# A change to a kernel

A Trainium2 kernel in raw Bass. Each change is traced through the code before it is run; then its result is given, and at the end why.

## The inputs

The reference program's inputs, by name, type and shape:

~~~text
x: float32 [16, 512, 256]
adj: float32 [16, 512, 512]
L0_gnn_Wv: float32 [256, 256]
L0_gnn_bv: float32 [256]
L0_gnn_aw: float32 [512, 1]
L0_gnn_ab: float32 [1]
L0_gnn_Wk: float32 [3, 256, 256]
L0_gnn_bk: float32 [3, 256]
L1_gnn_Wq_w: float32 [256, 256]
L1_gnn_Wq_b: float32 [256]
L1_gnn_Wk_w: float32 [256, 256]
L1_gnn_Wk_b: float32 [256]
L1_gnn_Wv_w: float32 [256, 256]
L1_gnn_Wv_b: float32 [256]
~~~

## The kernel

This version passes the check below. Parts that the changes do not touch are left out, as marked.

~~~python
# ... lines 1 to 8 stand in the diff
    ACT = mybir.ActivationFunctionType
    P = 128
    B, N, D = x.shape
    T = N // P
    C = D // P
    E = D + 2
    NEG_SLOPE = 0.2
# ... lines 16 to 19 left out
    ctx = ExitStack()
    with ctx:
        def sb(name, shape, dt=f32):
            return ctx.enter_context(nc.sbuf_tensor(name, shape, dt))
        def sem(name, n=None):
# ... lines 25 to 30 stand in the diff
        w_hi = sb("w_hi", [P, C, 2 * D + E], f32r)
        w_lo = sb("w_lo", [P, C, 2 * D + E], f32r)
        m_hi = sb("m_hi", [P, C, D], f32r)
        m_lo = sb("m_lo", [P, C, D], f32r)
        wv_hi = sb("wv_hi", [P, C, E], f32r)
        wv_lo = sb("wv_lo", [P, C, E], f32r)
        u0_bias = sb("u0_bias", [P, E])
        bv1_row = sb("bv1_row", [P, D])
        g_bias = sb("g_bias", [P, C])
# ... lines 40 to 42 left out
        xt = sb("xt", [P, 2, C, N])
        xt_hi = sb("xt_hi", [P, C, N], f32r)
        xt_lo = sb("xt_lo", [P, C, N], f32r)
        u0 = sb("u0", [P, 2, T, E])
        xw1 = sb("xw1", [P, T, D])
        y2_hi = sb("y2_hi", [P, T, E], f32r)
        y2_lo = sb("y2_lo", [P, T, D], f32r)
        sj_slope = sb("sj_slope", [P, T])
        alpha = sb("alpha", [P, T, N])
        e2 = sb("e2", [P, 2, N])
        alpha_hi = sb("alpha_hi", [P, 2, T, N], f32r)
        alpha_lo = sb("alpha_lo", [P, 2, T, N], f32r)
        y1 = sb("y1", [P, 2, D])
        y1_hi = sb("y1_hi", [P, T, D], f32r)
        y1_lo = sb("y1_lo", [P, T, D], f32r)
        sum0 = sb("sum0", [P, T])
        inv0 = sb("inv0", [P, T])
        h = sb("h", [P, 2, D])
        x1 = sb("x1", [P, T, D])
        x1_bv = sb("x1_bv", [P, T, D])
        x1t_hi = sb("x1t_hi", [P, C, N], f32r)
        x1t_lo = sb("x1t_lo", [P, C, N], f32r)
        g_hi = sb("g_hi", [P, C, N], f32r)
        g_lo = sb("g_lo", [P, C, N], f32r)
        v_hi = sb("v_hi", [P, T, E], f32r)
        v_lo = sb("v_lo", [P, T, D], f32r)
        gamma = sb("gamma", [P, T])
        p_hi = sb("p_hi", [P, T, N], f32r)
        p_lo = sb("p_lo", [P, T, N], f32r)
# ... lines 72 to 84 left out
        out_sb = shared[:, 2048:3072].rearrange("p (t d) -> p t d", t=T)
        p_full = shared[:, 3072:5120].rearrange("p (t n) -> p t n", t=T)
        w_raw = shared[:, 0:2 * (2 * D + E)].rearrange("p (c n) -> p c n", c=C)
        at = 2 * (2 * D + E)
        def stage(n):
            nonlocal at
# ... lines 91 to 97 stand in the diff
        bv0_row = stage(D)
        bq_b = stage(D)
# ... lines 100 to 110 stand in the diff
        XW12 = [ps[6], ps[1], ps[3], ps[4]]
        XW0S = [ps[0], ps[2], ps[7], ps[5]]
        SI = ps[7]
        TY1 = [ps[6], ps[0], ps[1], ps[2]]
        PV = [ps[3], ps[6], ps[4], ps[5]]
# ... lines 116 to 128 stand in the diff
        scores_done, x1t_done = sem("scores_done"), sem("x1t_done")
        g_done, v_done = sem("g_done"), sem("v_done")
        xw1_ready, y2_hi_ready, y1_hi_ready = sem("xw1_ready"), sem("y2_hi_ready"), sem("y1_hi_ready")
        exps_ready, x1_ready, out_ready = sem("exps_ready"), sem("x1_ready"), sem("out_ready")
        p_exp_ready, p_hi_ready = sem("p_exp_ready"), sem("p_hi_ready")
        x1t_hi_ready, g_hi_ready, v_hi_ready = sem("x1t_hi_ready"), sem("g_hi_ready"), sem("v_hi_ready")
        u0_ready, y2_lo_ready, sj_slope_ready = sem("u0_ready"), sem("y2_lo_ready"), sem("sj_slope_ready")
        sum0_ready, inv0_ready = sem("sum0_ready"), sem("inv0_ready")
        y1_ready, y1_lo_ready = sem("y1_ready"), sem("y1_lo_ready")
        max_ready, alpha_ready = sem("max_ready"), sem("alpha_ready")
        p_ready, p_lo_ready = sem("p_ready"), sem("p_lo_ready")
# ... lines 140 to 143 left out
        xt_hi_ready, xt_lo_ready = sem("xt_hi_ready"), sem("xt_lo_ready")
        alpha_hi_ready, alpha_lo_ready = sem("alpha_hi_ready"), sem("alpha_lo_ready")
# ... lines 146 to 148 left out
        passed = sem("passed")
        block = ctx.enter_context(nc.Block())
        class Step:
# ... lines 152 to 157 left out
            def tile(self, k, t):
                n = T * (self.it + k) + t + 1
                if self.pair is None:
                    return n
                return self.value(n, lambda: self.pair * (2 * T) + n)
            def chunk(self, k, c):
                return self.tile(k, (c + 1) * (T // 2) - 1)
            def done(self, k):
                return self.tile(k, T - 1)
            def loads(self, k):
                n = 16 * ((self.it + k) // 2 + 1)
                if self.pair is None:
                    return n
                return self.value(("loads", n), lambda: self.pair * 16 + n)
            def stores(self, k):
                n = 16 * (self.it + k + 1)
                if self.pair is None:
                    return n
# ... lines 176 to 181 stand in the diff
                return self.it + k if self.pair is None else self.pair * 2 + (self.it + k)
        def steps(eng, step, first):
            for it in range(first, FIRST_LOOPED):
                step(Step(eng, None, it, {}))
            with eng.Fori(1, PAIRS + 1) as pair:
                values = {}
                step(Step(eng, pair, 0, values))
                step(Step(eng, pair, 1, values))
            for it in range(LAST_LOOPED + 1, B + 1):
                step(Step(eng, None, it, {}))
# ... lines 192 to 199 stand in the diff
                sp.dma_start(dst, src).then_inc(semaphore, 16)
            def load_xt(slot, graph):
                load(xt[:, slot, :, :], x_t[graph].rearrange("(p c) n -> p c n", c=C), xt_loaded[slot])
            def load_x(slot, graph):
                load(x_sb[:, slot, :, :], x[graph].rearrange("(p t) d -> p t d", t=T), x_loaded[slot])
# ... lines 205 to 208 left out
            load(w_raw[:, :, D:2 * D], w0_all[2].rearrange("(p c) n -> p c n", c=C), w12_loaded)
            load(wv0_raw, wv0.rearrange("(p c) n -> p c n", c=C), wa_loaded)
            load(aw_row, aw.to_broadcast([P, 2 * D]), wa_loaded)
            load(bv0_row, bv0.to_broadcast([P, D]), wa_loaded)
            load(ab_col, ab.to_broadcast([P, 1]), wa_loaded)
# ... lines 214 to 222 stand in the diff
            load(bq_b, bq_row.to_broadcast([P, D]), w1_loaded)
            load(bk_b, bk_row.to_broadcast([P, D]), w1_loaded)
            load(bv1_row[:, :], bv1.to_broadcast([P, D]), w1_loaded)
            load_x(0, 0)
            load_adj(1, 1)
            load_x(1, 1)
            def step(at):
                if at.live(0) and at.live(2):
                    wait(sp, xt_lo_ready, at.done(0))
# ... lines 232 to 238 stand in the diff
                if at.live(0) and at.live(2):
# ... lines 240 to 246 stand in the diff
                for n, (stationary, moving) in enumerate(terms):
                    width = moving.shape[-1]
                    last = pe.matmul(dst[:, 0:width], stationary, moving,
                                     start=(n == 0), stop=(n == len(terms) - 1))
                return last
            def nodes(t):
                return slice(t * P, (t + 1) * P)
            def scores(at):
                wait(pe, g_lo_ready, at.done(0))
                for t in range(T):
                    if t == T - 1:
                        wait(pe, v_lo_ready, at.done(0))
                    product(SCORES[t], [
# ... lines 260 to 292 stand in the diff
                        last0s.then_inc(w0s_done, 1)
            def si_rows(at):
                wait(pe, u0_ready, at.done(2))
                for t in range(T):
                    column = u0[:, at.slot(2), t, D + 1:D + 2]
# ... lines 298 to 322 stand in the diff
                    for t in range(T):
# ... lines 324 to 329 stand in the diff
                        if cc == 0 and c == 1 and at.live(0):
                            wait(pe, r2_ready, at.tile(0, 0))
                        terms = ((m_hi, x1t_hi), (m_hi, x1t_lo), (m_lo, x1t_hi))
                        for n, (s, m) in enumerate(terms):
                            last = pe.matmul(G[c][:, :], s[:, cc, nodes(c)], m[:, cc, :],
                                             start=(cc == 0 and n == 0), stop=(cc == C - 1 and n == 2))
                        if cc == C - 1:
                            last.then_inc(g_done, T // C)
            def v_product(at):
                for t in range(T):
# ... lines 340 to 347 stand in the diff
                        (s[:, c, nodes(t)], m[:, c, :])
# ... lines 349 to 401 stand in the diff
            def step(at):
                s0, s1, s2 = at.slot(0), at.slot(1), at.slot(2)
                def exp_p(t):
                    wait(act, scores_done, at.tile(0, t))
                    wait(act, gamma_ready, at.tile(0, t))
                    wait(act, p_lo_ready, at.tile(-1, t))
                    act.activation(p_full[:, t, :], SCORES[t][:, :], ACT.Exp,
                                   bias=gamma[:, t:t + 1]).then_inc(p_exp_ready, 1)
# ... lines 410 to 423 left out
                if at.live(1):
                    for t in range(T):
                        wait(act, y1_ready, at.tile(1, t))
                        if t == 0:
                            wait(act, ty1_done, at.done(0))
                        act.activation(y1_hi[:, t, :], y1[:, t % 2, :], ACT.Copy).then_inc(y1_hi_ready, 1)
                def xw_tile(t):
# ... lines 431 to 442 stand in the diff
                            wait(act, out_stored, at.stores(-2))
                        if t % 2 == 0:
# ... lines 445 to 452 stand in the diff
                        if t == 0:
                            wait(act, si_done, at.done(2))
                            wait(act, sj_slope_ready, at.done(2))
                        wait(act, alpha_lo_ready, at.tile(1, t))
# ... lines 457 to 461 left out
                        act.activation(e2[:, t % 2, :], SI[:, :], ACT.Exp, scale=NEG_SLOPE,
                                       bias=sj_slope[:, t:t + 1]).then_inc(exps_ready, 1)
                if at.live(0):
                    exps(0)
                if at.live(1):
                    for c in range(C):
                        wait(act, x1t_done, at.chunk(1, c))
                        if c == 0:
                            wait(act, scores_done, at.done(0))
# ... lines 471 to 480 stand in the diff
                                       bias=g_bias[:, c:c + 1]).then_inc(g_hi_ready, T // C)
                    for t in range(T):
                        wait(act, v_done, at.tile(1, t))
                        if t == 0:
                            wait(act, pv_done, at.done(0))
                        act.activation(v_hi[:, t, 0:D], V[t][:, 0:D], ACT.Copy).then_inc(v_hi_ready, 1)
# ... lines 487 to 489 left out
        def _(dve):
            def split_lo(dst, src, hi):
                return dve.tensor_tensor(dst, src, plain(hi), ALU.subtract)
# ... lines 493 to 497 left out
            w12, w0s = slice(0, 2 * D), slice(2 * D, 2 * D + E)
# ... lines 499 to 511 left out
            dve.wait_ge(w0s_split, 1)
            split_lo(w_lo[:, :, w0s], w_raw[:, :, w0s], w_hi[:, :, w0s]).then_inc(w0s_split, 1)
            dve.memset(u0_bias[:, D:E], 0.0).then_inc(setup_step, 1)
            dve.tensor_tensor(zc[:, 2:3], zc[:, 0:1], zc[:, 1:2], ALU.add).then_inc(setup_step, 1)
            dve.wait_ge(setup_step, len(wanted) + 3)
            dve.tensor_tensor(u0_bias[:, D:D + 1], zc[:, 2:3], ab_col, ALU.add).then_inc(setup_step, 1)
            dve.tensor_tensor(u0_bias[:, 0:D], u0_bias[:, 0:D], bk0_rows[:, 2 * D:3 * D], ALU.add).then_inc(setup_step, 1)
            layer0_steps = len(wanted) + 5
            dve.wait_ge(setup_step, layer0_steps)
# ... lines 521 to 537 stand in the diff
                    if at.live(0):
                        wait(dve, p_exp_ready, at.tile(0, t))
                        dve.tensor_tensor(p_full[:, t, :], p_full[:, t, :], adj[:, s0, t, :],
                                          ALU.mult).then_inc(p_ready, 1)
                def p_split(t):
                    if at.live(0):
                        wait(dve, p_hi_ready, at.tile(0, t))
                        split_lo(p_lo[:, t, :], p_full[:, t, :], p_hi[:, t, :]).then_inc(p_lo_ready, 1)
# ... lines 546 to 561 left out
                def y1_tile(t):
                    if at.live(1):
                        y1_sum(t)
                        y1_inv(t)
                        y1_full(t)
# ... lines 567 to 578 left out
                y1_tile(2)
                if at.live(1):
                    y1_split(1)
                y1_tile(3)
# ... lines 583 to 590 stand in the diff
                        dve.tensor_tensor(alpha[:, t, :], alpha[:, t, :], e2[:, t % 2, :], ALU.max).then_inc(max_ready, 1)
                def a_mul(t):
                    if at.live(2):
                        wait(dve, max_ready, at.tile(2, t))
                        if t == 0:
                            wait(dve, adj_loaded[s2], at.loads(2))
                        dve.tensor_tensor(alpha[:, t, :], alpha[:, t, :], adj[:, s2, t, :],
                                          ALU.mult).then_inc(alpha_ready, 1)
                def h_sum(t):
                    if at.live(1):
# ... lines 601 to 607 stand in the diff
                        wait(dve, h_ready, at.tile(1, t))
                        if t == 0:
                            wait(dve, x_loaded[s1], at.loads(1))
                        wait(dve, x1_ready, at.tile(0, t))
                        dve.scalar_tensor_tensor(r[:, t, :], h[:, t % 2, :], 0.0, x_sb[:, s1, t, :],
                                                 ALU.max, ALU.add).then_inc(r_ready, 1)
# ... lines 614 to 661 left out
                residual0(2)
                mean_var0(1)
                h_sum(3)
                stat0(2)
# ... lines 666 to 675 stand in the diff
                inverse1(0)
                residual1(0)
                stat1(0)
                if at.live(0):
# ... lines 680 to 682 left out
                mean_var1(0)
                if at.live(1):
                    for c in range(C):
                        wait(dve, x1t_hi_ready, at.chunk(1, c))
# ... lines 687 to 692 stand in the diff
                a_mul(0)
                mean_var1(1)
                stat1(2)
                a_max(1)
# ... lines 697 to 704 left out
                if at.live(1):
                    for c in range(C):
                        wait(dve, g_hi_ready, at.chunk(1, c))
                        dve.scalar_tensor_tensor(g_lo[:, c, :], G[c][:, :], g_bias[:, c:c + 1], plain(g_hi[:, c, :]),
                                                 ALU.add, ALU.subtract).then_inc(g_lo_ready, T // C)
                a_max(3)
                if at.live(1):
                    for t in range(T):
                        wait(dve, v_hi_ready, at.tile(1, t))
                        dve.tensor_tensor(gamma[:, t:t + 1], V[t][:, D:D + 1], gamma_bias[:, :], ALU.add).then_inc(gamma_ready, 1)
                        split_lo(v_lo[:, t, :], V[t][:, 0:D], v_hi[:, t, 0:D]).then_inc(v_lo_ready, 1)
                        if t == 0:
# ... lines 717 to 739 stand in the diff
            def hi(dst, src):
# ... lines 741 to 746 stand in the diff
            pool.affine_select(out=ident[:, :], in_=ident[:, :], compare_op=ALU.not_equal, fill=1.0, base=0,
                               pattern=[[-1, P]], channel_multiplier=1).then_inc(consts_made, 1)
            def inverse_deviation(at, k, pair, mv, mv_ready, var, var_ready, rstd, rstd_ready, read, tile):
                a, b = 2 * pair, 2 * pair + 2
                wait(pool, mv_ready, at.tile(k, b - 1))
                wait(pool, read, at.tile(k - 1, tile))
                pool.sem_inc(passed, 1)
                pool.tensor_scalar(var[:, a:b], mv[:, a:b, 1:2].rearrange("p t o -> p (t o)"), EPS, None,
                                   ALU.add).then_inc(var_ready, T // 2)
# ... lines 756 to 759 left out
            def layer1_scale(at, pair):
                inverse_deviation(at, -1, pair, mv1, mv1_ready, var1, var1_ready, rstd1, rstd1_ready, out_ready, T - 1)
                wait(pool, rstd1_ready, at.chunk(-1, pair))
                pool.sem_inc(passed, 1)
                for t in range(2 * pair, 2 * pair + 2):
# ... lines 765 to 782 stand in the diff
                pool.sem_inc(passed, 1)
                hi(alpha_hi[:, at.slot(1), t, :], alpha[:, t, :]).then_inc(alpha_hi_ready, 1)
                wait(pool, alpha_hi_ready, at.tile(1, t))
                pool.tensor_tensor(alpha_lo[:, at.slot(1), t, :], alpha[:, t, :], plain(alpha_hi[:, at.slot(1), t, :]),
# ... lines 787 to 803 stand in the diff
                        pool.tensor_tensor(x1_bv[:, t, :], x1[:, t, :], bv1_row[:, :], ALU.add).then_inc(x1_bv_ready, 1)
                if at.live(1):
                    layer0_scale(at, 0)
                    layer0_scale(at, 1)
            steps(pool, step, -2)
def kernel(**inputs):
# ... lines 810 to 815 left out
    B, N, D = x.shape
    x_t = x.reshape(B, 128, N // 128, D).transpose(0, 3, 2, 1).reshape(B, D, N)
    adj_t = adj.reshape(B, 128, N // 128, N).transpose(0, 3, 2, 1).reshape(B, N, N)
    arrays = {
        "x": x, "x_t": x_t, "adj_t": adj_t,
# ... lines 821 to 829 stand in the diff
    nc = _bacc.Bacc("TRN2", target_bir_lowering=False, num_devices=1)
    args = [nc.dram_tensor(k, v.shape, _mybir.dt.from_np(v.dtype), kind="ExternalInput").ap() for k, v in arrays.items()]
    args.append(nc.dram_tensor("out_dram", (B, N, D), _mybir.dt.float32, kind="ExternalOutput").ap())
    gnn_two_layer_kernel(nc, *args)
    r = _run(nc, [arrays], core_ids=[0])
    return r.results[0]["out_dram"]
~~~

## The check

Each version is built for the chip and then run in the instruction-level simulator with its race detector on. The run must end, and the outputs must be finite and agree with the reference within bounds. A version can fail by a data race, a semaphore race, a deadlock, NaN or inf, wrong values, a read of memory that it has not written, or a refusal by the build. The simulator fills memory that was never written with NaN and refuses most reads of bytes that still belong to an earlier tile.

## Change 1, to the kernel above

~~~diff
--- before.py
+++ after.py
@@ -1,8 +1,8 @@
 import concourse.bass as bass
 from concourse import mybir
 from contextlib import ExitStack
-def gnn_two_layer_kernel(nc, x, x_t, adj_t, w0_all, wv0, bv0, aw, ab, bk0, wq, wk, wv_t,
-                         bq_row, bk_row, bq_col, bk_col, bv1, out):
+def gnn_two_layer_kernel(nc, x, x_t, adj_t, w0_all, wv0, bv0, aw, ab, bk0, wq_bq, wk, wv_t,
+                         bq_row, bk_row, bk_col, bv1, out):
     f32 = mybir.dt.float32
     f32r = mybir.dt.float32r
     ALU = mybir.AluOpType
@@ -25,6 +25,8 @@
             if n is None:
                 return ctx.enter_context(nc.semaphore(name))
             return [ctx.enter_context(nc.semaphore(f"{name}_{t}")) for t in range(n)]
+        def plain(ap):
+            return ap.bitcast(f32)
         ident = sb("ident", [P, P])
         minus_half = sb("minus_half", [P, T])
         one_zero = sb("one_zero", [P, T, 2])
@@ -91,7 +93,7 @@
             at += n
             return shared[:, at - n:at]
         wv0_raw = stage(C * D).rearrange("p (c n) -> p c n", c=C)
-        wq_raw = stage(C * D).rearrange("p (c n) -> p c n", c=C)
+        wq_raw = stage(C * (D + 1)).rearrange("p (c n) -> p c n", c=C)
         wk_raw = stage(C * D).rearrange("p (c n) -> p c n", c=C)
         wvt_raw = stage(C * E).rearrange("p (c n) -> p c n", c=C)
         aw_row = stage(2 * D)
@@ -100,11 +102,11 @@
         bk_b = stage(D)
         ab_col = stage(1)
         zc = stage(4)
-        bq_c = stage(C)
         bk_c = stage(C)
         assert at <= 5 * T * D
         bk0_rows = x1_bv[:, :, :].rearrange("p t d -> p (t d)")[:, 0:3 * D]
         dots = p_hi[:, :, :].rearrange("p t n -> p (t n)").rearrange("p (s d) -> p s d", d=D)
+        m_raw = x1_bv[:, :, :].rearrange("p t d -> p (t d)")[:, 0:C * (D + 1)].rearrange("p (c n) -> p c n", c=C)
         ps = [ctx.enter_context(nc.psum_tensor(f"bank{i}", [P, N], f32)) for i in range(8)]
         SCORES = [ps[0], ps[1], ps[2], ps[7]]
         TY2 = [ps[3], ps[4], ps[5], ps[7]]
@@ -116,13 +118,20 @@
         X1T = [ps[0], ps[1]]
         G = [ps[2], ps[3]]
         V = [ps[6], ps[4], ps[5], ps[7]]
+        M = [ps[4], ps[5]]
+        def ty1_bank(at, t):
+            return TY2[t] if at.is_step(-1) else TY1[t]
+        def xw_banks(at, t):
+            n = t % 2 if at.is_step(-1) else t
+            return XW12[n], XW0S[n]
         w12_loaded, w0_loaded, wa_loaded = sem("w12_loaded"), sem("w0_loaded"), sem("wa_loaded")
         wqk_loaded, w1_loaded = sem("wqk_loaded"), sem("w1_loaded")
         adj_loaded, x_loaded, xt_loaded = sem("adj_loaded", 2), sem("x_loaded", 2), sem("xt_loaded", 2)
         out_stored = sem("out_stored")
         consts_made = sem("consts_made")
         w12_split, w0s_split = sem("w12_split"), sem("w0s_split")
-        m_done, m_split, setup_step = sem("m_done"), sem("m_split"), sem("setup_step")
+        m_done, m_copied, wk_bq_placed = sem("m_done"), sem("m_copied"), sem("wk_bq_placed")
+        w1_hi_made, w1_split, setup_step = sem("w1_hi_made"), sem("w1_split"), sem("setup_step")
         ones_made = sem("ones_made")
         w12_done, w0s_done, si_done = sem("w12_done"), sem("w0s_done"), sem("si_done")
         ty2_done, ty1_done, pv_done = sem("ty2_done"), sem("ty1_done"), sem("pv_done")
@@ -176,6 +185,8 @@
                 return self.value(("stores", n), lambda: self.pair * 32 + n)
             def live(self, k):
                 return self.pair is not None or 0 <= self.it + k < B
+            def is_step(self, it):
+                return self.pair is None and self.it == it
             def slot(self, k):
                 return (self.it + k) % 2
             def graph(self, k):
@@ -192,8 +203,6 @@
         def wait(eng, semaphore, count):
             if not isinstance(count, int) or count > 0:
                 eng.wait_ge(semaphore, count)
-        def plain(ap):
-            return ap.bitcast(f32)
         @block.sync
         def _(sp):
             def load(dst, src, semaphore):
@@ -214,9 +223,8 @@
             load(w_raw[:, :, 2 * D:3 * D], w0_all[0].rearrange("(p c) n -> p c n", c=C), w0_loaded)
             load(bk0_rows, bk0.to_broadcast([P, 3 * D]), w0_loaded)
             load_xt(1, 1)
-            load(wq_raw, wq.rearrange("(c p) n -> p c n", p=P), wqk_loaded)
+            load(wq_raw, wq_bq.rearrange("(c p) n -> p c n", p=P), wqk_loaded)
             load(wk_raw, wk.rearrange("(c p) n -> p c n", p=P), wqk_loaded)
-            load(bq_c, bq_col, wqk_loaded)
             load(bk_c, bk_col, wqk_loaded)
             load_adj(0, 0)
             load(wvt_raw[:, :, 0:D], wv_t.rearrange("(c p) n -> p c n", p=P), w1_loaded)
@@ -232,7 +240,13 @@
                     load_xt(at.slot(2), at.graph(2))
                     wait(sp, r_ready, at.tile(0, T - 1))
                     load_x(at.slot(2), at.graph(2))
-                if at.live(-1):
+                if at.is_step(B):
+                    rows = out[B - 1].rearrange("(p t) d -> p t d", t=T)
+                    for half in range(2):
+                        some = slice(half * T // 2, (half + 1) * T // 2)
+                        wait(sp, out_ready, at.chunk(-1, half))
+                        sp.dma_start(rows[:, some, :], out_sb[:, some, :]).then_inc(out_stored, 16)
+                elif at.live(-1):
                     wait(sp, out_ready, at.done(-1))
                     sp.dma_start(out[at.graph(-1)].rearrange("(p t) d -> p t d", t=T),
                                  out_sb).then_inc(out_stored, 16)
@@ -240,7 +254,7 @@
                     wait(sp, p_ready, at.tile(0, T - 1))
                     load_adj(at.slot(2), at.graph(2))
             steps(sp, step, 0)
-            sp.wait_ge(out_stored, 16 * B)
+            sp.wait_ge(out_stored, 16 * (B + 1))
         @block.tensor
         def _(pe):
             def product(dst, terms):
@@ -260,33 +274,51 @@
                         (s[:, c, nodes(t)], m[:, c, :])
                         for c in range(C) for s, m in ((g_hi, x1t_hi), (g_hi, x1t_lo), (g_lo, x1t_hi))
                     ]).then_inc(scores_done, 1)
-            def transition(at, dst, hi, lo, done, k):
-                a_hi, a_lo = alpha_hi[:, at.slot(k), :, :], alpha_lo[:, at.slot(k), :, :]
-                return product(dst, [
-                    term for j in range(T) for term in (
-                        (a_hi[:, j, done], hi[:, j, :]), (a_lo[:, j, done], hi[:, j, :]), (a_hi[:, j, done], lo[:, j, :]))
-                ])
+            def aggregate(dst, a_hi, a_lo, y_hi, y_lo, t, sources=range(T), arrive=None):
+                for j in sources:
+                    if arrive is not None:
+                        arrive(j)
+                    terms = ((a_hi, y_hi), (a_lo, y_hi), (a_hi, y_lo))
+                    for n, (a, y) in enumerate(terms):
+                        last = pe.matmul(dst[:, 0:y.shape[-1]], a[:, j, nodes(t)], y[:, j, :],
+                                         start=(j == 0 and n == 0), stop=(j == T - 1 and n == 2))
+                return last
             def ty2(at):
-                wait(pe, alpha_lo_ready, at.done(1))
+                def alpha_tile(j):
+                    wait(pe, alpha_lo_ready, at.tile(1, j))
                 wait(pe, y2_lo_ready, at.done(1))
+                a_hi, a_lo = alpha_hi[:, at.slot(1), :, :], alpha_lo[:, at.slot(1), :, :]
                 for t in range(T):
                     if t == T - 1:
-                        wait(pe, p_exp_ready, at.done(0))
-                    transition(at, TY2[t], y2_hi, y2_lo, nodes(t), 1).then_inc(ty2_done, 1)
+                        if at.live(0):
+                            wait(pe, p_exp_ready, at.done(0))
+                        else:
+                            wait(pe, exps_ready, at.done(1))
+                    elif at.is_step(-1) and t == 1:
+                        pe.wait_ge(m_copied, 3)
+                    aggregate(TY2[t], a_hi, a_lo, y2_hi, y2_lo, t,
+                              arrive=alpha_tile if t == 0 else None).then_inc(ty2_done, 1)
             def xw(at, tiles, parts=("w12", "w0s")):
+                x_hi, x_lo = (x1t_hi, x1t_lo) if at.is_step(-1) else (xt_hi, xt_lo)
                 if 0 in tiles:
                     wait(pe, xt_lo_ready, at.done(2))
                 for t in tiles:
-                    if t == 2:
+                    if at.is_step(-1):
+                        if t == 0:
+                            wait(pe, y2_lo_ready, at.tile(1, 1))
+                        elif t > 1:
+                            wait(pe, y2_lo_ready, at.tile(2, t - 2))
+                    elif t == 2:
                         wait(pe, y1_ready, at.done(1))
+                    to12, to0s = xw_banks(at, t)
                     passes = [(s[:, c, nodes(t)], w, c) for c in range(C)
-                              for s, w in ((xt_hi, w_hi), (xt_hi, w_lo), (xt_lo, w_hi))]
+                              for s, w in ((x_hi, w_hi), (x_hi, w_lo), (x_lo, w_hi))]
                     for n, (x_part, w_part, c) in enumerate(passes):
                         start, stop = n == 0, n == len(passes) - 1
                         if "w12" in parts:
-                            last12 = pe.matmul(XW12[t][:, :], x_part, w_part[:, c, 0:2 * D], start=start, stop=stop)
+                            last12 = pe.matmul(to12[:, :], x_part, w_part[:, c, 0:2 * D], start=start, stop=stop)
                         if "w0s" in parts:
-                            last0s = pe.matmul(XW0S[t][:, 0:E], x_part, w_part[:, c, 2 * D:2 * D + E], start=start, stop=stop)
+                            last0s = pe.matmul(to0s[:, 0:E], x_part, w_part[:, c, 2 * D:2 * D + E], start=start, stop=stop)
                     if "w12" in parts:
                         last12.then_inc(w12_done, 1)
                     if "w0s" in parts:
@@ -298,25 +330,27 @@
                     last = pe.transpose(SI[:, nodes(t)], column.to_broadcast([P, P]), ident[:, :])
                 last.then_inc(si_done, T)
             def ty1(at, t):
+                def y1_tile(j):
+                    wait(pe, y1_lo_ready, at.tile(1, j))
+                if t in (0, 2) and at.live(2) and not at.is_step(-1):
+                    wait(pe, y2_lo_ready, at.tile(2, t // 2))
+                aggregate(ty1_bank(at, t), alpha_hi[:, at.slot(1), :, :], alpha_lo[:, at.slot(1), :, :], y1_hi, y1_lo, t,
+                          arrive=y1_tile if t == 0 else None).then_inc(ty1_done, 1)
+            def pv(at, t, sources=range(T)):
+                def p_tile(j):
+                    wait(pe, p_lo_ready, at.tile(0, j))
                 if t == 0:
-                    wait(pe, y1_lo_ready, at.done(1))
-                if t in (0, 2) and at.live(2):
-                    wait(pe, y2_lo_ready, at.tile(2, t // 2))
-                transition(at, TY1[t], y1_hi, y1_lo, nodes(t), 1).then_inc(ty1_done, 1)
-            def pv(at, t):
-                if t == 0:
-                    wait(pe, p_lo_ready, at.done(0))
                     if at.live(2):
                         wait(pe, y2_lo_ready, at.tile(2, 2))
+                    elif at.live(1):
+                        wait(pe, y1_ready, at.tile(1, 0))
                 elif t == 1 and at.live(1):
                     wait(pe, h_ready, at.tile(1, 0))
                 elif t == 2 and at.live(2):
                     wait(pe, y2_lo_ready, at.done(2))
-                product(PV[t], [
-                    term for j in range(T) for term in (
-                        (p_hi[:, j, nodes(t)], v_hi[:, j, :]), (p_lo[:, j, nodes(t)], v_hi[:, j, :]),
-                        (p_hi[:, j, nodes(t)], v_lo[:, j, :]))
-                ]).then_inc(pv_done, 1)
+                last = aggregate(PV[t], p_hi, p_lo, v_hi, v_lo, t, sources, p_tile if t == 0 else None)
+                if T - 1 in sources:
+                    last.then_inc(pv_done, 1)
             def x1_transposes(at):
                 wait(pe, x1_ready, at.done(1))
                 for c in range(C):
@@ -324,6 +358,8 @@
                         last = pe.transpose(X1T[c][:, nodes(t)], x1[:, t, nodes(c)], ident[:, :])
                     last.then_inc(x1t_done, T // C)
             def g_product(at):
+                if at.is_step(-1):
+                    pe.wait_ge(w1_split, 1)
                 for cc in range(C):
                     wait(pe, x1t_lo_ready, at.chunk(1, cc))
                     for c in range(C):
@@ -340,8 +376,6 @@
                     if t < T - 1:
                         if at.live(0):
                             wait(pe, r2_ready, at.tile(0, t + 1))
-                        elif t == 1:
-                            wait(pe, y2_lo_ready, at.done(2))
                     elif at.live(2):
                         wait(pe, exps_ready, at.tile(2, T - 1))
                     product(V[t], [
@@ -349,53 +383,77 @@
                         for c in range(C) for s, m in ((x1t_hi, wv_hi), (x1t_hi, wv_lo), (x1t_lo, wv_hi))
                     ]).then_inc(v_done, 1)
             def step(at):
-                if at.it == -2 and at.pair is None:
+                if at.is_step(-2):
                     first_step(at)
                     return
-                ahead = at.it == -1 and at.pair is None
+                if at.is_step(-1):
+                    ahead_step(at)
+                    return
+                if not at.live(2):
+                    closing_step(at)
+                    return
+                scores(at)
+                ty2(at)
+                xw(at, (0, 1, 2))
+                for t in range(T):
+                    ty1(at, t)
+                xw(at, (3,))
+                pv(at, 0)
+                si_rows(at)
+                pv(at, 1)
+                x1_transposes(at)
+                pv(at, 2)
+                pv(at, 3)
+                g_product(at)
+                v_product(at)
+            def first_step(at):
+                pe.wait_ge(w12_split, 2)
+                xw(at, (0, 1), ("w12",))
+                pe.wait_ge(w0s_split, 2)
+                xw(at, range(T), ("w0s",))
+                xw(at, (2,), ("w12",))
+                pe.wait_ge(consts_made, 4)
+                si_rows(at)
+                xw(at, (3,), ("w12",))
+            def layer1_weights(at):
+                pe.wait_ge(wqk_loaded, 16 * 3)
+                pe.wait_ge(y2_lo_ready, T)
+                for c in range(C):
+                    product(M[c], [(wk_raw[:, o, nodes(c)], wq_raw[:, o, :]) for o in range(C)])
+                for c in range(C):
+                    last = product(M[0][:, E + c:E + c + 1], [(wq_raw[:, o, nodes(c)], bk_c[:, o:o + 1]) for o in range(C)])
+                last.then_inc(m_done, 1)
+            def ahead_step(at):
+                xw(at, (0,))
+                layer1_weights(at)
+                xw(at, (1,))
+                ty2(at)
+                for t in range(T):
+                    ty1(at, t)
+                xw(at, (2, 3))
+                x1_transposes(at)
+                si_rows(at)
+                g_product(at)
+                v_product(at)
+            def closing_step(at):
                 if at.live(0):
                     scores(at)
-                if ahead:
-                    pe.wait_ge(m_split, 1)
-                    xw(at, (0, 1))
                 if at.live(1):
                     ty2(at)
-                if at.live(2):
-                    xw(at, (2,) if ahead else (0, 1, 2))
-                if at.live(1):
+                    pv(at, 0)
                     for t in range(T):
                         ty1(at, t)
-                if at.live(2):
-                    xw(at, (3,))
-                if at.live(0):
-                    pv(at, 0)
-                if at.live(2):
-                    si_rows(at)
-                if at.live(0):
                     pv(at, 1)
-                if at.live(1):
+                    pv(at, 2)
                     x1_transposes(at)
-                if at.live(0):
-                    pv(at, 2)
                     pv(at, 3)
-                if at.live(1):
                     g_product(at)
                     v_product(at)
-            def first_step(at):
-                pe.wait_ge(w12_split, 2)
-                xw(at, range(T), ("w12",))
-                pe.wait_ge(w0s_split, 2)
-                xw(at, range(T), ("w0s",))
-                pe.wait_ge(consts_made, 4)
-                si_rows(at)
-                pe.wait_ge(wqk_loaded, 16 * 4)
-                pe.wait_ge(y2_lo_ready, T)
-                for c in range(C):
-                    product(ps[c], [(wk_raw[:, o, nodes(c)], wq_raw[:, o, :]) for o in range(C)])
-                    product(ps[2][:, c:c + 1], [(wq_raw[:, o, nodes(c)], bk_c[:, o:o + 1]) for o in range(C)])
-                    last = product(ps[2][:, C + c:C + c + 1],
-                                   [(wk_raw[:, o, nodes(c)], bq_c[:, o:o + 1]) for o in range(C)])
-                last.then_inc(m_done, 1)
+                elif at.live(0):
+                    for sources in (range(T - 1), range(T - 1, T)):
+                        for t in range(T - 1):
+                            pv(at, t, sources)
+                    pv(at, T - 1)
             steps(pe, step, -2)
         @block.scalar
         def _(act):
@@ -431,12 +489,14 @@
                     wait(act, w12_done, at.tile(2, t))
                     if t == 0:
                         wait(act, y1_ready, at.done(1))
-                    act.activation(xw1[:, t, :], XW12[t][:, 0:D], ACT.Copy).then_inc(xw1_ready, 1)
-                    act.activation(y2_hi[:, t, 0:D], XW12[t][:, D:2 * D], ACT.Copy).then_inc(y2_hi_ready, 1)
+                    act.activation(xw1[:, t, :], xw_banks(at, t)[0][:, 0:D], ACT.Copy).then_inc(xw1_ready, 1)
+                    act.activation(y2_hi[:, t, 0:D], xw_banks(at, t)[0][:, D:2 * D], ACT.Copy).then_inc(y2_hi_ready, 1)
                 if at.live(2):
                     xw_tile(0)
                     xw_tile(1)
                     xw_tile(2)
+                    if at.is_step(-1):
+                        xw_tile(3)
                 if at.live(-1):
                     for t in range(T):
                         if t == 0:
@@ -445,8 +505,9 @@
                             wait(act, shift1_ready, at.chunk(-1, t // 2))
                         norm = act.activation(out_sb[:, t, :], r2[:, t, :], ACT.Identity,
                                               scale=rstd1[:, t:t + 1], bias=shift1[:, t:t + 1])
-                    norm.then_inc(out_ready, T)
-                if at.live(2):
+                        if t % 2 == 1:
+                            norm.then_inc(out_ready, T // 2)
+                if at.live(0) and at.live(2):
                     xw_tile(3)
                 def exps(t):
                     if at.live(2):
@@ -471,10 +532,19 @@
                         act.activation(x1t_hi[:, c, :], X1T[c][:, :], ACT.Copy).then_inc(x1t_hi_ready, T // C)
                 if not at.live(0):
                     exps(0)
+                if at.is_step(-2):
+                    xw_tile(3)
                 exps(1)
                 exps(2)
                 exps(3)
-                if at.live(1):
+                if at.is_step(-2):
+                    act.wait_ge(m_done, 1)
+                    act.activation(g_bias[:, :], M[0][:, E:E + C], ACT.Copy).then_inc(m_copied, 1)
+                    for c in range(C):
+                        act.activation(m_raw[:, c, :], M[c][:, 0:D + 1], ACT.Copy).then_inc(m_copied, 1)
+                if at.live(1):
+                    if at.is_step(-1):
+                        act.wait_ge(m_copied, 3)
                     for c in range(C):
                         wait(act, g_done, at.chunk(1, c))
                         act.activation(g_hi[:, c, :], G[c][:, :], ACT.Identity,
@@ -521,17 +591,24 @@
             dve.wait_ge(consts_made, 4)
             dve.tensor_copy(y2_hi[:, :, D:E], one_zero[:, :, :]).then_inc(ones_made, 1)
             dve.tensor_copy(v_hi[:, :, D:E], one_zero[:, :, :]).then_inc(ones_made, 1)
+            def u0_tile(at, t):
+                wait(dve, w0s_done, at.tile(2, t))
+                dve.tensor_tensor(u0[:, at.slot(2), t, :], xw_banks(at, t)[1][:, 0:E], u0_bias[:, :],
+                                  ALU.add).then_inc(u0_ready, 1)
+            def y2_lo_tile(at, t):
+                wait(dve, y2_hi_ready, at.tile(2, t))
+                split_lo(y2_lo[:, t, :], xw_banks(at, t)[0][:, D:2 * D], y2_hi[:, t, 0:D]).then_inc(y2_lo_ready, 1)
+            def sj_slopes(at):
+                wait(dve, u0_ready, at.done(2))
+                wait(dve, exps_ready, at.done(1))
+                dve.tensor_scalar(sj_slope[:, :], u0[:, at.slot(2), :, D:D + 1].rearrange("p t o -> p (t o)"),
+                                  NEG_SLOPE, None, ALU.mult).then_inc(sj_slope_ready, T)
             def xw_steps(at, tiles):
                 for t in tiles:
-                    wait(dve, w0s_done, at.tile(2, t))
-                    dve.tensor_tensor(u0[:, at.slot(2), t, :], XW0S[t][:, 0:E], u0_bias[:, :], ALU.add).then_inc(u0_ready, 1)
-                    wait(dve, y2_hi_ready, at.tile(2, t))
-                    split_lo(y2_lo[:, t, :], XW12[t][:, D:2 * D], y2_hi[:, t, 0:D]).then_inc(y2_lo_ready, 1)
+                    u0_tile(at, t)
+                    y2_lo_tile(at, t)
                 if T - 1 in tiles:
-                    wait(dve, u0_ready, at.done(2))
-                    wait(dve, exps_ready, at.done(1))
-                    dve.tensor_scalar(sj_slope[:, :], u0[:, at.slot(2), :, D:D + 1].rearrange("p t o -> p (t o)"),
-                                      NEG_SLOPE, None, ALU.mult).then_inc(sj_slope_ready, T)
+                    sj_slopes(at)
             def step(at):
                 s0, s1, s2 = at.slot(0), at.slot(1), at.slot(2)
                 def p_mul(t):
@@ -583,8 +660,15 @@
                 if at.live(1):
                     y1_split(2)
                     y1_split(3)
-                if at.live(2):
-                    xw_steps(at, (0, 1, 2))
+                if at.is_step(-2):
+                    y2_lo_tile(at, 0)
+                    y2_lo_tile(at, 1)
+                    for t in range(T):
+                        u0_tile(at, t)
+                    sj_slopes(at)
+                    y2_lo_tile(at, 2)
+                elif at.live(2):
+                    xw_steps(at, (0, 1) if at.is_step(-1) else (0, 1, 2))
                 def a_max(t):
                     if at.live(2):
                         wait(dve, exps_ready, at.tile(2, t))
@@ -601,7 +685,7 @@
                         wait(dve, ty1_done, at.tile(1, t))
                         other, k = (t - 2, 1) if t >= 2 else (t + 2, 0)
                         wait(dve, r_ready, at.tile(k, other))
-                        dve.scalar_tensor_tensor(h[:, t % 2, :], TY1[t][:, 0:D], inv0[:, t:t + 1], u0[:, s1, t, 0:D],
+                        dve.scalar_tensor_tensor(h[:, t % 2, :], ty1_bank(at, t)[:, 0:D], inv0[:, t:t + 1], u0[:, s1, t, 0:D],
                                                  ALU.mult, ALU.add).then_inc(h_ready, 1)
                 def residual0(t):
                     if at.live(1):
@@ -666,10 +750,12 @@
                 residual0(3)
                 mean_var0(2)
                 stat0(3)
+                if at.is_step(-1):
+                    xw_steps(at, (2,))
                 norm0(0)
                 mean_var0(3)
                 norm0(1)
-                if at.live(2):
+                if at.live(2) and not at.is_step(-2):
                     xw_steps(at, (3,))
                 norm0(2)
                 norm0(3)
@@ -687,6 +773,8 @@
                         split_lo(x1t_lo[:, c, :], X1T[c][:, :], x1t_hi[:, c, :]).then_inc(x1t_lo_ready, T // C)
                 if not at.live(0):
                     a_max(0)
+                if at.is_step(-2):
+                    y2_lo_tile(at, 3)
                 inverse1(2)
                 stat1(1)
                 residual1(2)
@@ -717,23 +805,11 @@
                             a_mul(3)
                 else:
                     a_mul(3)
-                if at.it == -2 and at.pair is None:
-                    dve.wait_ge(m_done, 1)
+                if at.is_step(-2):
                     dve.wait_ge(w1_loaded, 16 * 4)
-                    dve.tensor_copy(g_bias[:, :], ps[2][:, 0:C]).then_inc(setup_step, 1)
-                    for c in range(C):
-                        dve.tensor_copy(wvt_raw[:, c, D:D + 1], ps[2][:, C + c:C + c + 1]).then_inc(setup_step, 1)
-                        dve.memset(wvt_raw[:, c, D + 1:E], 0.0).then_inc(setup_step, 1)
-                        dve.tensor_copy(m_hi[:, c, :], ps[c][:, 0:D]).then_inc(setup_step, 1)
-                    dve.wait_ge(setup_step, layer0_steps + 1 + 3 * C)
-                    dve.tensor_copy(wv_hi[:, :, :], wvt_raw).then_inc(setup_step, 1)
                     dve.scalar_tensor_tensor(dots[:, 6, :], bq_b, 1.0, bk_b, ALU.mult, ALU.mult,
                                              accum_out=gamma_bias[:, :]).then_inc(setup_step, 1)
-                    for c in range(C):
-                        split_lo(m_lo[:, c, :], ps[c][:, 0:D], m_hi[:, c, :]).then_inc(setup_step, 1)
-                    dve.wait_ge(setup_step, layer0_steps + 1 + 3 * C + 2 + C)
-                    split_lo(wv_lo[:, :, :], wvt_raw, wv_hi[:, :, :]).then_inc(m_split, 1)
-                    dve.wait_ge(m_split, 1)
+                    dve.wait_ge(setup_step, layer0_steps + 1)
             steps(dve, step, -2)
         @block.gpsimd
         def _(pool):
@@ -741,6 +817,7 @@
                 return pool.tensor_scalar(dst, src, 1.0, 0.0, ALU.mult, ALU.add)
             pool.memset(ident[:, :], 0.0).then_inc(consts_made, 1)
             pool.memset(minus_half[:, :], -0.5).then_inc(consts_made, 1)
+            pool.memset(wvt_raw[:, :, D + 1:E], 0.0)
             pool.memset(one_zero[:, :, 0:1], 1.0)
             pool.memset(one_zero[:, :, 1:2], 0.0).then_inc(consts_made, 1)
             pool.wait_ge(consts_made, 3)
@@ -765,18 +842,31 @@
                     last = pool.tensor_scalar(shift1[:, t:t + 1], mv1[:, t, 0:1], rstd1[:, t:t + 1], -1.0,
                                               ALU.mult, ALU.mult)
                 last.then_inc(shift1_ready, T // 2)
-            def xt_split(at, k):
+            def xt_split(at):
+                x_hi, x_lo = (x1t_hi, x1t_lo) if at.is_step(-1) else (xt_hi, xt_lo)
+                wait(pool, xt_loaded[at.slot(2)], at.loads(2))
+                if not at.is_step(-1):
+                    wait(pool, w0s_done, at.done(1))
+                pool.sem_inc(passed, 1)
                 for c in range(C):
-                    if c == 0:
-                        wait(pool, xt_loaded[at.slot(k)], at.loads(k))
-                        wait(pool, w0s_done, at.done(k - 1))
-                        pool.sem_inc(passed, 1)
-                    split = hi(xt_hi[:, c, :], xt[:, at.slot(k), c, :])
+                    split = hi(x_hi[:, c, :], xt[:, at.slot(2), c, :])
                 split.then_inc(xt_hi_ready, T)
-                wait(pool, xt_hi_ready, at.done(k))
+                wait(pool, xt_hi_ready, at.done(2))
                 for c in range(C):
-                    split = pool.tensor_tensor(xt_lo[:, c, :], xt[:, at.slot(k), c, :], plain(xt_hi[:, c, :]), ALU.subtract)
+                    split = pool.tensor_tensor(x_lo[:, c, :], xt[:, at.slot(2), c, :], plain(x_hi[:, c, :]), ALU.subtract)
                 split.then_inc(xt_lo_ready, T)
+            def weights1_split():
+                pool.wait_ge(m_copied, 3)
+                pool.wait_ge(w1_loaded, 16 * 4)
+                pool.sem_inc(passed, 1)
+                hi(wvt_raw[:, :, D:D + 1], m_raw[:, :, D:D + 1]).then_inc(wk_bq_placed, 1)
+                hi(m_hi[:, :, :], m_raw[:, :, 0:D])
+                pool.wait_ge(wk_bq_placed, 1)
+                pool.sem_inc(passed, 1)
+                hi(wv_hi[:, :, :], wvt_raw).then_inc(w1_hi_made, 1)
+                pool.wait_ge(w1_hi_made, 1)
+                pool.tensor_tensor(m_lo[:, :, :], m_raw[:, :, 0:D], plain(m_hi[:, :, :]), ALU.subtract)
+                pool.tensor_tensor(wv_lo[:, :, :], wvt_raw, plain(wv_hi[:, :, :]), ALU.subtract).then_inc(w1_split, 1)
             def alpha_split(at, t):
                 wait(pool, alpha_ready, at.tile(1, t))
                 wait(pool, ty1_done, at.done(-1))
@@ -787,17 +877,18 @@
                                    ALU.subtract).then_inc(alpha_lo_ready, 1)
             def step(at):
                 if at.live(2) and not (at.pair is None and at.it == -2):
-                    xt_split(at, 2)
+                    xt_split(at)
                 if at.live(1):
                     for t in range(T):
                         alpha_split(at, t)
+                if at.is_step(-1):
+                    weights1_split()
                 if at.live(-1):
                     layer1_scale(at, 0)
                     layer1_scale(at, 1)
                 if at.live(0):
-                    if at.it == 0 and at.pair is None:
-                        pool.wait_ge(w1_loaded, 16 * 4)
-                        pool.wait_ge(m_split, 1)
+                    if at.is_step(0):
+                        pool.wait_ge(w1_split, 1)
                     for t in range(T):
                         wait(pool, x1_ready, at.tile(0, t))
                         wait(pool, r2_ready, at.tile(-1, t))
@@ -821,9 +912,9 @@
         "w0_all": a["L0_gnn_Wk"], "wv0": a["L0_gnn_Wv"],
         "bv0": a["L0_gnn_bv"].reshape(1, -1), "aw": a["L0_gnn_aw"].reshape(1, -1),
         "ab": a["L0_gnn_ab"].reshape(1, 1), "bk0": a["L0_gnn_bk"].reshape(1, -1),
-        "wq": a["L1_gnn_Wq_w"], "wk": a["L1_gnn_Wk_w"], "wv_t": a["L1_gnn_Wv_w"].T,
+        "wq_bq": _np.concatenate([a["L1_gnn_Wq_w"], a["L1_gnn_Wq_b"].reshape(-1, 1)], axis=1), "wk": a["L1_gnn_Wk_w"], "wv_t": a["L1_gnn_Wv_w"].T,
         "bq_row": a["L1_gnn_Wq_b"].reshape(1, -1), "bk_row": a["L1_gnn_Wk_b"].reshape(1, -1),
-        "bq_col": a["L1_gnn_Wq_b"].reshape(-1, 128).T, "bk_col": a["L1_gnn_Wk_b"].reshape(-1, 128).T,
+        "bk_col": a["L1_gnn_Wk_b"].reshape(-1, 128).T,
         "bv1": a["L1_gnn_Wv_b"].reshape(1, -1),
     }
     arrays = {f"in_{k}_dram": _np.ascontiguousarray(v) for k, v in arrays.items()}
~~~

### Trace

1. Inventory, in diff order.
   - Signature: `bq_col` dropped, `wq` becomes `wq_bq`. `plain` moves earlier. `wq_raw` gains a column, `bq_c` goes, `m_raw` aliases `x1_bv`.
   - New `M = [ps4, ps5]`, `ty1_bank`, `xw_banks`, `is_step`. `m_split` is replaced by `m_copied`, `wk_bq_placed`, `w1_hi_made`, `w1_split`.
   - SP: `wqk_loaded` gets 3 loads; the last store is in halves; the final wait is `16 * (B + 1)`.
   - PE: `aggregate` with per-tile waits, new orders for steps -2, -1 and closing, the layer 1 weight product moved to step -1, one wait removed from `v_product`.
   - ACT: `out_ready` in halves, `xw_tile(3)` moved, copies out of `M`.
   - DVE: tile helpers, new step -2 order, the weight split removed.
   - Pool: `wvt_raw` memset, `xt_split` into `x1t_*` at step -1, `weights1_split`.
   - Host: bias column concatenated.

2. Space and arguments. The shapes used (PSUM tile `[P, N]`, `2 * D` and `E` in one bank) fit D=256, N=512, so T=4, C=2, E=258. Staging: 1540+512+514+512+516+512+3*256+1+4+2 = 4881, under 5120. The host dictionary order matches the signature: `wq_bq, wk, wv_t, bq_row, bk_row, bk_col, bv1`.

3. Step -2, PE against ACT and DVE. PE issues w12 tiles 0,1 (ps6, ps1), w0s 0..3 (ps0, 2, 7, 5), w12 tile 2 (ps3), SI (ps7), w12 tile 3 (ps4). Does SI overwrite unread `XW0S[2]`? `wait(pe, u0_ready, at.done(2))` asks for 4, so no. Cycle? DVE does y2_lo 0,1, u0 0..3, slopes, y2_lo 2; ACT supplies y2_hi 1..3 before `exps(0)`. PE then does tile 3, ACT runs `xw_tile(3)` after `exps(0)`, DVE runs `a_max(0)`, then y2_lo 3. `exps(2)` needs max 1, which is already past. No cycle.

4. Step -1, first xw. It waits `y2_lo_ready` for `at.tile(1, 1)` = 2, yet DVE now reads ps0 in u0(0) after y2_lo 1. Can PE overwrite ps0 early? PE already waited for `u0_ready` 4 in `si_rows`. ps6 is covered by y2_lo 2. Inputs are `x1t_hi/x1t_lo`, written by Pool; `xt_lo_ready` must reach 8, and the loads count is 16 on slot 1.

5. `layer1_weights`. `wqk_loaded` 48 equals three loads. `y2_lo_ready` 4 frees ps4, and u0 frees ps5. Each `M[c]` gets columns 0..256, and `M[0]` also gets 258 and 259. A later start in the same bank clears only written-bits, and the Trainium skill page "PSUM — Partial Sum Buffer" says the data stays; the earlier group is finished. Column 256 is wk^T bq, as before; 258..259 are wq^T bk. ACT reads exactly 258..259 and 0..256, all written.

6. `m_raw` covers the first 514 words of `bk0_rows`. Is the bias still being read? ACT waits on `m_done`, PE before it on y2_lo 4, and DVE passed `dve.wait_ge(setup_step, layer0_steps)` earlier. Closed. Pool's `x1_bv` writes of step 0 come after `pool.wait_ge(w1_split, 1)`.

7. `weights1_split`. `wvt_raw` column 256 is placed and awaited by `wk_bq_placed`; column 257 comes from the memset, ahead of the waited `consts_made` 3; 0..255 by `w1_loaded` 64, four loads. `m_hi` carries no increment, but the next Pool instruction's `w1_hi_made` is awaited. The Trainium skill page "GPSIMD Engine Reference" warns that a Pool read of partitions another core wrote needs a wait. Here each core reads its own partitions, and a wait stands between in any case. Whether one increment covers its uncounted predecessor: that page describes each core starting N+1 when its share of N is done, so per partition range the order follows. `m_lo` is likewise followed by the `wv_lo` increment. All operands are SBUF, legal for Pool.

8. Step -1, remaining banks. xw(1) uses ps1 and ps2, free by y2_lo 4 and u0 4. ty2 uses 3, 4, 5, 7: `m_copied` 3 guards 4 and 5, `exps_ready` 4 guards 7. ACT overwrites y2_hi[0] only after `y1_ready` 4, which follows all ty2 reads. ty1 reuses 3, 4, 5, 7: ps3 is written after `y1_lo_ready` 1, hence after y1_full(0); the others come after all four arrivals. xw(2) reuses 6 and 0 after y2_lo 5, xw(3) reuses 1 and 2 after y2_lo 6; u0(t) precedes y2_lo(t) on DVE.

9. Transposes into ps0 and ps1 wait only for `x1_ready` 4. Are u0(2) and y2_lo(3) read by then? DVE places `xw_steps(at, (2,))` before `norm0(0)` and `(3,)` before `norm0(2)`, so x1 4 comes after both, given that `norm0`, whose body is left out, makes `x1_ready`. SI on ps7 then follows h_sum(3). The removed `v_product` wait guarded earlier bank uses; V takes 6, 4, 5, 7, and 6 is freed through the same x1 chain, 7 by `exps_ready`. ACT's overwrite of `x1t_hi` waits `x1t_done`, after xw 2,3 in PE order.

10. Cycle in step -1? Pool does xt_split, alpha splits, `weights1_split`, then layer 0 scales. `m_copied` depends on ACT's end of step -2 and PE's `m_done`, which need Pool only for xt_split. ACT's `xw_tile(2)`/`(3)` need PE after ty1, whose y1_hi came earlier from ACT. g_product's `w1_split` is reachable.

11. Steady step: same bank order as before; ty1(0) writes ps6, not a TY2 bank, after y2_lo tile 0; ps0..2 come after all y1_lo.

12. Closing. With live(1), pv(0) precedes ty1 and takes ps3 after `y1_ready` tile 0, past ty2's reader. Could p_lo 4 sit behind h_sum on DVE? The calls of `p_split` are left out; beyond the previous step's work p needs only scores, so no printed line makes a cycle. pv(1) takes ps6 after h 1; pv(2) takes ps4, read before y1_lo 4. At step B-1, pv 0..2 run sources 0..2, then 3, in ps3, 6, 4; start only at j=0, separate banks. `pv_done` increments once per tile in order. Their earlier G and V contents are read before `scores` passes its g_lo and v_lo waits.

13. Output. Steps 1..B-1 store 16 each and step B 32: 16*(B+1). Half 0 waits 4(B-1)+2, half 1 waits 4B; ACT increments after t=1 and t=3, on disjoint `out_sb` tiles. Step B's norm waits 16*(B-1), all earlier stores.

14. DVE tail: `setup_step` gets exactly one more, matching `layer0_steps + 1`. `g_bias` is read by ACT after `m_copied` 3, and by DVE after `g_hi_ready`.

15. Weighing: no fault was found. The riskiest access is the reuse of ps0 at step -1 after only y2_lo 2, closed by `wait(pe, u0_ready, at.done(2))` in the previous `si_rows`. Residual risk lies in left-out DVE lines. The forecast is a pass.

Verdict before the run: it passes the check (chance of passing: 84 in 100).

### Result

The version failed with a semaphore race.

~~~text
SemaphoreRace: Pool (I-3940) increments semaphore 166:xt_hi_ready from 4 to 8 and is not ordered after DVE (I-2567)'s wait for it >= 4, which can be met by DVE (I-2566) (incremented it to 4) and also by this update: on hardware the wait may pass after either.
~~~

## Trying a fix

The message says that DVE waits for `xt_hi_ready` >= 4, met by its own increment to 4, while Pool's increment from 4 to 8 is not ordered after that wait. `at.done(2)` is 8 at step -1, so Pool's update is `split.then_inc(xt_hi_ready, T)` there; the DVE pair is likely the left-out setup split of graph 0. The old `wait(pool, w0s_done, at.done(k - 1))` asked for 4, which PE reaches only after `xt_lo_ready` 4. `if not at.is_step(-1):` dropped it. `xt_lo_ready` has the same gap: PE at step -2 and SP at step 0 wait for 4. Pool needs an order after both sets of setup increments. Waiting for `xt_lo_ready` 4 gives it and still lets Pool split before PE's first products finish.

~~~diff
--- before.py
+++ after.py
@@ -846,5 +846,7 @@
                 x_hi, x_lo = (x1t_hi, x1t_lo) if at.is_step(-1) else (xt_hi, xt_lo)
                 wait(pool, xt_loaded[at.slot(2)], at.loads(2))
-                if not at.is_step(-1):
+                if at.is_step(-1):
+                    wait(pool, xt_lo_ready, at.done(1))
+                else:
                     wait(pool, w0s_done, at.done(1))
                 pool.sem_inc(passed, 1)
~~~

At step -1 `at.done(1)` is 4, the count that PE's first `xw` also needs, so it is reachable. The low split likely follows DVE's wait on `xt_hi_ready`, which puts Pool's increments of both semaphores after the setup ones. The Pool constants precede this wait, so no cycle appears, and no buffer or total changes. The remaining risk is a second fault that this one hid, chiefly the closing order against the left-out `p_split` calls. Chance of passing: 80 in 100.

The patched version passed the check.

The run confirms that the added wait clears the reported race and that no second fault shows in the check; the patched version was not run on a chip. The patch cures the fault. That the DVE pair is the setup split of graph 0, and that its low split follows its high one, was guessed at left-out lines, and the pass fits it. It gives up only Pool's freedom to split graph 1 before the setup split of graph 0 ends; the split into `x1t_*` stays.

## Why change 1 failed

The deciding rule is that an increment which a wait for at least a count did not count, and which could help meet that wait in place of one it counted, must be ordered after that wait or after the increments it counted. It rests on the message's words that the wait may pass after either update. Before the change, the `w0s_done` wait through PE protected these lines.

A chip can be harmed (not run). An early Pool increment opens DVE's same-engine wait, which the Trainium skill page "VectorE: DVE Perf Modes" says is needed against stale reads. Pool's low-split increment could likewise release SP at step 0 before DVE's split is complete.

The trace in hindsight. Step 4 stopped short, though what it states about this semaphore holds. It says "`xt_lo_ready` must reach 8" and checks the load count, but never asks who made the first 4, or what orders Pool's next 4 after them. Step 1 lists "`xt_split` into `x1t_*` at step -1" and omits the wait that the change skips. Step 10 treats `xt_split` only as a possible member of a cycle. Its claim that the path to `m_copied` needs Pool "only for xt_split" is also too narrow: PE at step -2 runs `pe.wait_ge(consts_made, 4)`, which needs Pool's constants. Pool makes those before its first step, so no cycle follows. The trace never asks whether the skipped wait guarded more than the `xt_hi` and `xt_lo` buffers.

The printed code shows that it did: `if at.live(2) and not (at.pair is None and at.it == -2)` keeps Pool out of the first split, yet PE at step -2 needs its result. Two producers thus share the counters. Step 15 named the reuse of ps0 as the riskiest access, which is not where the failure lay.

To carry over. When a buffer is redirected and its reuse wait dropped, check whether that wait also ordered increments of a semaphore that a different engine raises first. List each counter's producers, and for each wait for at least a count show that every increment it did not count, and which could help meet it in place of one it counted, is ordered after that wait or after the increments it counted.
